# Reworked tail of the tower for the last chunk: the MLP head spread over seven PSUM banks, with an early first layer and evacuation shared by the Scalar and Vector engines

A Trainium2 kernel in raw Bass, reviewed for correctness before it was run.

## The reference

~~~python
import numpy as np
import jax
import jax.numpy as jnp
def _softmax(x, axis=-1):
    return jax.nn.softmax(x, axis=axis)
def _gelu(x):
    return jax.nn.gelu(x, approximate=True)
def _silu(x):
    return jax.nn.silu(x)
def _sigmoid(x):
    return jax.nn.sigmoid(x)
def _layernorm(x, axis=-1, eps=1e-05):
    m = jnp.mean(x, axis=axis, keepdims=True)
    v = jnp.var(x, axis=axis, keepdims=True)
    return (x - m) / jnp.sqrt(v + eps)
def _scatter_add(tgt, idx, src, axis=0):
    return tgt.at[idx].add(src)
def _segment_sum(src, seg, n):
    return jax.ops.segment_sum(src, seg, n)
kernel_name = 'mk_dlrm_tower_d1_rec_r8_5de726'
def setup_inputs(seed: int=0):
    np.random.seed(seed)
    _w = jnp.asarray
    def _rec_inputs():
        import jax
        import jax.numpy as jnp
        _tk = jax.random.key(seed)
        dense_ctx = jax.random.normal(jax.random.fold_in(_tk, 190), (1024, 16), jnp.float32)
        ids = jnp.stack([jax.random.randint(jax.random.fold_in(_tk, 200 + f), (1024,), 0, v, jnp.int32) for f, v in enumerate([125000, 125000, 12500, 1250, 1000, 1000, 12500, 1000, 1250, 1250, 125000, 12500, 1250, 1000, 12500, 1250, 1250, 1250, 1000, 1250, 1250, 1250, 1250, 1000, 1000, 1000, 1250, 12500, 12500, 1250, 12500, 1250])], axis=1)
        tbl_0 = 0.05 * jax.random.normal(jax.random.fold_in(_tk, 500 + 0), (125000, 64), jnp.float32)
        tbl_1 = 0.05 * jax.random.normal(jax.random.fold_in(_tk, 500 + 1), (125000, 64), jnp.float32)
        tbl_2 = 0.05 * jax.random.normal(jax.random.fold_in(_tk, 500 + 2), (12500, 64), jnp.float32)
        tbl_3 = 0.05 * jax.random.normal(jax.random.fold_in(_tk, 500 + 3), (1250, 64), jnp.float32)
        tbl_4 = 0.05 * jax.random.normal(jax.random.fold_in(_tk, 500 + 4), (1000, 64), jnp.float32)
        tbl_5 = 0.05 * jax.random.normal(jax.random.fold_in(_tk, 500 + 5), (1000, 64), jnp.float32)
        tbl_6 = 0.05 * jax.random.normal(jax.random.fold_in(_tk, 500 + 6), (12500, 64), jnp.float32)
        tbl_7 = 0.05 * jax.random.normal(jax.random.fold_in(_tk, 500 + 7), (1000, 64), jnp.float32)
        tbl_8 = 0.05 * jax.random.normal(jax.random.fold_in(_tk, 500 + 8), (1250, 64), jnp.float32)
        tbl_9 = 0.05 * jax.random.normal(jax.random.fold_in(_tk, 500 + 9), (1250, 64), jnp.float32)
        tbl_10 = 0.05 * jax.random.normal(jax.random.fold_in(_tk, 500 + 10), (125000, 64), jnp.float32)
        tbl_11 = 0.05 * jax.random.normal(jax.random.fold_in(_tk, 500 + 11), (12500, 64), jnp.float32)
        tbl_12 = 0.05 * jax.random.normal(jax.random.fold_in(_tk, 500 + 12), (1250, 64), jnp.float32)
        tbl_13 = 0.05 * jax.random.normal(jax.random.fold_in(_tk, 500 + 13), (1000, 64), jnp.float32)
        tbl_14 = 0.05 * jax.random.normal(jax.random.fold_in(_tk, 500 + 14), (12500, 64), jnp.float32)
        tbl_15 = 0.05 * jax.random.normal(jax.random.fold_in(_tk, 500 + 15), (1250, 64), jnp.float32)
        tbl_16 = 0.05 * jax.random.normal(jax.random.fold_in(_tk, 500 + 16), (1250, 64), jnp.float32)
        tbl_17 = 0.05 * jax.random.normal(jax.random.fold_in(_tk, 500 + 17), (1250, 64), jnp.float32)
        tbl_18 = 0.05 * jax.random.normal(jax.random.fold_in(_tk, 500 + 18), (1000, 64), jnp.float32)
        tbl_19 = 0.05 * jax.random.normal(jax.random.fold_in(_tk, 500 + 19), (1250, 64), jnp.float32)
        tbl_20 = 0.05 * jax.random.normal(jax.random.fold_in(_tk, 500 + 20), (1250, 64), jnp.float32)
        tbl_21 = 0.05 * jax.random.normal(jax.random.fold_in(_tk, 500 + 21), (1250, 64), jnp.float32)
        tbl_22 = 0.05 * jax.random.normal(jax.random.fold_in(_tk, 500 + 22), (1250, 64), jnp.float32)
        tbl_23 = 0.05 * jax.random.normal(jax.random.fold_in(_tk, 500 + 23), (1000, 64), jnp.float32)
        tbl_24 = 0.05 * jax.random.normal(jax.random.fold_in(_tk, 500 + 24), (1000, 64), jnp.float32)
        tbl_25 = 0.05 * jax.random.normal(jax.random.fold_in(_tk, 500 + 25), (1000, 64), jnp.float32)
        tbl_26 = 0.05 * jax.random.normal(jax.random.fold_in(_tk, 500 + 26), (1250, 64), jnp.float32)
        tbl_27 = 0.05 * jax.random.normal(jax.random.fold_in(_tk, 500 + 27), (12500, 64), jnp.float32)
        tbl_28 = 0.05 * jax.random.normal(jax.random.fold_in(_tk, 500 + 28), (12500, 64), jnp.float32)
        tbl_29 = 0.05 * jax.random.normal(jax.random.fold_in(_tk, 500 + 29), (1250, 64), jnp.float32)
        tbl_30 = 0.05 * jax.random.normal(jax.random.fold_in(_tk, 500 + 30), (12500, 64), jnp.float32)
        tbl_31 = 0.05 * jax.random.normal(jax.random.fold_in(_tk, 500 + 31), (1250, 64), jnp.float32)
        _rk = jax.random.fold_in(_tk, 7)
        W_top1 = 0.0441942 * jax.random.normal(jax.random.fold_in(_tk, 801), (512, 512), jnp.float32)
        W_top2 = 0.0441942 * jax.random.normal(jax.random.fold_in(_tk, 802), (512, 256), jnp.float32)
        W_top3 = 0.0625 * jax.random.normal(jax.random.fold_in(_tk, 803), (256, 1), jnp.float32)
        b_top1 = jnp.zeros((512,), jnp.float32)
        b_top2 = jnp.zeros((256,), jnp.float32)
        return (dense_ctx, ids, tbl_0, tbl_1, tbl_2, tbl_3, tbl_4, tbl_5, tbl_6, tbl_7, tbl_8, tbl_9, tbl_10, tbl_11, tbl_12, tbl_13, tbl_14, tbl_15, tbl_16, tbl_17, tbl_18, tbl_19, tbl_20, tbl_21, tbl_22, tbl_23, tbl_24, tbl_25, tbl_26, tbl_27, tbl_28, tbl_29, tbl_30, tbl_31, W_top1, b_top1, W_top2, b_top2, W_top3)
    dense_ctx, ids, tbl_0, tbl_1, tbl_2, tbl_3, tbl_4, tbl_5, tbl_6, tbl_7, tbl_8, tbl_9, tbl_10, tbl_11, tbl_12, tbl_13, tbl_14, tbl_15, tbl_16, tbl_17, tbl_18, tbl_19, tbl_20, tbl_21, tbl_22, tbl_23, tbl_24, tbl_25, tbl_26, tbl_27, tbl_28, tbl_29, tbl_30, tbl_31, W_top1, b_top1, W_top2, b_top2, W_top3 = _rec_inputs()
    def _L0_rec_setup():
        import jax, jax.numpy as jnp
        import numpy as np
        B = 256
        NUM_FIELDS = 32
        EMBED = 64
        P = NUM_FIELDS * (NUM_FIELDS - 1) // 2
        _ROW, _COL = np.triu_indices(NUM_FIELDS, k=1)
        ROW_IDX = jnp.asarray(_ROW, dtype=jnp.int32)
        COL_IDX = jnp.asarray(_COL, dtype=jnp.int32)
        key = jax.random.key(seed)
        k1, k2 = jax.random.split(key)
        emb_inputs = jax.random.normal(k1, (B, NUM_FIELDS, EMBED), dtype=jnp.float32)
        fan_in = P * EMBED
        fan_out = EMBED
        std = float(np.sqrt(2.0 / (fan_in + fan_out)))
        kernel = jax.random.normal(k2, (EMBED, P, EMBED), dtype=jnp.float32) * std
        return {'emb_inputs': emb_inputs, 'kernel': kernel}
    _L0_rec_all = _L0_rec_setup()
    _L0_rec_in = {k: v for k, v in _L0_rec_all.items() if k in ('kernel',)}
    del _L0_rec_all
    return {'dense_ctx': dense_ctx, 'ids': ids, 'tbl_0': tbl_0, 'tbl_1': tbl_1, 'tbl_2': tbl_2, 'tbl_3': tbl_3, 'tbl_4': tbl_4, 'tbl_5': tbl_5, 'tbl_6': tbl_6, 'tbl_7': tbl_7, 'tbl_8': tbl_8, 'tbl_9': tbl_9, 'tbl_10': tbl_10, 'tbl_11': tbl_11, 'tbl_12': tbl_12, 'tbl_13': tbl_13, 'tbl_14': tbl_14, 'tbl_15': tbl_15, 'tbl_16': tbl_16, 'tbl_17': tbl_17, 'tbl_18': tbl_18, 'tbl_19': tbl_19, 'tbl_20': tbl_20, 'tbl_21': tbl_21, 'tbl_22': tbl_22, 'tbl_23': tbl_23, 'tbl_24': tbl_24, 'tbl_25': tbl_25, 'tbl_26': tbl_26, 'tbl_27': tbl_27, 'tbl_28': tbl_28, 'tbl_29': tbl_29, 'tbl_30': tbl_30, 'tbl_31': tbl_31, 'W_top1': W_top1, 'b_top1': b_top1, 'W_top2': W_top2, 'b_top2': b_top2, 'W_top3': W_top3, 'L0_rec_kernel': _L0_rec_in['kernel']}
def reference(dense_ctx, ids, tbl_0, tbl_1, tbl_2, tbl_3, tbl_4, tbl_5, tbl_6, tbl_7, tbl_8, tbl_9, tbl_10, tbl_11, tbl_12, tbl_13, tbl_14, tbl_15, tbl_16, tbl_17, tbl_18, tbl_19, tbl_20, tbl_21, tbl_22, tbl_23, tbl_24, tbl_25, tbl_26, tbl_27, tbl_28, tbl_29, tbl_30, tbl_31, W_top1, b_top1, W_top2, b_top2, W_top3, L0_rec_kernel):
    import jax
    import jax.numpy as jnp
    def _L0_rec_ref(emb_inputs, kernel):
        import jax, jax.numpy as jnp
        import numpy as np
        B = 256
        NUM_FIELDS = 32
        EMBED = 64
        P = NUM_FIELDS * (NUM_FIELDS - 1) // 2
        _ROW, _COL = np.triu_indices(NUM_FIELDS, k=1)
        ROW_IDX = jnp.asarray(_ROW, dtype=jnp.int32)
        COL_IDX = jnp.asarray(_COL, dtype=jnp.int32)
        p = emb_inputs[:, ROW_IDX]
        q = emb_inputs[:, COL_IDX]
        return jnp.einsum('bne,hne,bnh->bn', p, kernel, q)
    e = jnp.stack([tbl_0[ids[:, 0]], tbl_1[ids[:, 1]], tbl_2[ids[:, 2]], tbl_3[ids[:, 3]], tbl_4[ids[:, 4]], tbl_5[ids[:, 5]], tbl_6[ids[:, 6]], tbl_7[ids[:, 7]], tbl_8[ids[:, 8]], tbl_9[ids[:, 9]], tbl_10[ids[:, 10]], tbl_11[ids[:, 11]], tbl_12[ids[:, 12]], tbl_13[ids[:, 13]], tbl_14[ids[:, 14]], tbl_15[ids[:, 15]], tbl_16[ids[:, 16]], tbl_17[ids[:, 17]], tbl_18[ids[:, 18]], tbl_19[ids[:, 19]], tbl_20[ids[:, 20]], tbl_21[ids[:, 21]], tbl_22[ids[:, 22]], tbl_23[ids[:, 23]], tbl_24[ids[:, 24]], tbl_25[ids[:, 25]], tbl_26[ids[:, 26]], tbl_27[ids[:, 27]], tbl_28[ids[:, 28]], tbl_29[ids[:, 29]], tbl_30[ids[:, 30]], tbl_31[ids[:, 31]]], axis=1)
    z = _L0_rec_ref(e, L0_rec_kernel)
    z = z.reshape(z.shape[0], -1)
    h = jnp.concatenate([z, dense_ctx], axis=1)
    h = jnp.maximum(h @ W_top1 + b_top1, 0.0)
    h = jnp.maximum(h @ W_top2 + b_top2, 0.0)
    y = h @ W_top3
    return y
_drawn_inputs = setup_inputs
def setup_inputs(seed=0):
    import zlib
    import numpy as np
    out = dict(_drawn_inputs(seed))
    spreads = {'b_top1': (0.0, 0.1), 'b_top2': (0.0, 0.1)}
    factors = {'tbl_0': 8.0,
     'tbl_1': 8.0,
     'tbl_2': 8.0,
     'tbl_3': 8.0,
     'tbl_4': 8.0,
     'tbl_5': 8.0,
     'tbl_6': 8.0,
     'tbl_7': 8.0,
     'tbl_8': 8.0,
     'tbl_9': 8.0,
     'tbl_10': 8.0,
     'tbl_11': 8.0,
     'tbl_12': 8.0,
     'tbl_13': 8.0,
     'tbl_14': 8.0,
     'tbl_15': 8.0,
     'tbl_16': 8.0,
     'tbl_17': 8.0,
     'tbl_18': 8.0,
     'tbl_19': 8.0,
     'tbl_20': 8.0,
     'tbl_21': 8.0,
     'tbl_22': 8.0,
     'tbl_23': 8.0,
     'tbl_24': 8.0,
     'tbl_25': 8.0,
     'tbl_26': 8.0,
     'tbl_27': 8.0,
     'tbl_28': 8.0,
     'tbl_29': 8.0,
     'tbl_30': 8.0,
     'tbl_31': 8.0,
     'L0_rec_kernel': 8.0}
    for name, (base, spread) in spreads.items():
        noise = np.random.default_rng([zlib.crc32(name.encode()), seed]).standard_normal(out[name].shape)
        drawn = base * np.exp(spread * noise) if base else spread * noise
        out[name] = jnp.asarray(drawn.astype(out[name].dtype))
    for name, factor in factors.items():
        out[name] = (out[name] * factor).astype(out[name].dtype)
    return out
~~~

## The kernel before

This version passed the check below.

~~~python
from contextlib import ExitStack
import numpy as np
import concourse.bass as bass
from concourse import mybir
F32 = mybir.dt.float32
I32 = mybir.dt.int32
ALU = mybir.AluOpType
ACT = mybir.ActivationFunctionType
AXIS = mybir.AxisListType
P = 128
BATCH, FIELDS, EMBED, DENSE = 1024, 32, 64, 16
HIDDEN1, HIDDEN2 = 512, 256
CHUNK = 256
CHUNKS = BATCH // CHUNK
CT = CHUNK // P
TILES = BATCH // P
COUPLES = FIELDS // 2
QUADS = FIELDS // 4
NQUAD = CHUNKS * QUADS
MT1, MT2 = HIDDEN1 // P, HIDDEN2 // P
BANK = 512
GROUPS = 4
def part_list():
    parts = []
    for k in range(QUADS):
        parts.append((k, None, None))
        for m in (2 * k, 2 * k + 1):
            parts += [(k, m, 2 * cp) for cp in range(k)]
    return parts
PARTS = part_list()
NPART = len(PARTS)
BATCH_PAIRS = [0, 0, 1, 1, 1, 1, 2, 2]
def unit_list():
    units = []
    for k in range(QUADS):
        own = [n for n in range(NPART) if PARTS[n][0] == k]
        units.append(("inner", own[0], 0))
        couples = [(x, m) for x in range(0, k - 1, 2) for m in range(2)][:BATCH_PAIRS[k]]
        firsts = [own[1 + m * k + x] for x, m in couples]
        batch = [("batch", n, t) for n in firsts for t in range(CT)]
        fields = [("fields", n, 0) for n in own[1:] if n not in firsts and n - 1 not in firsts]
        count = len(batch) + len(fields)
        places = [x * count // len(batch) for x in range(len(batch))]
        units += [batch.pop(0) if x in places else fields.pop(0) for x in range(count)]
    return units
UNITS = unit_list()
NU = len(UNITS)
NUNIT = CHUNKS * NU
FIRST_OF = [u for u in range(NU) if UNITS[u][0] == "inner"]
SUMMED = [u for u in range(NU) if UNITS[u][0] != "batch"]
NS = len(SUMMED)
BATCHED = [u for u in range(NU) if UNITS[u][0] == "batch"]
NB = len(BATCHED)
FIRST_PARTS = [UNITS[u][1] for u in BATCHED if UNITS[u][2] == 0]
BIL_RING, PROD_RING, ROWS_RING, IN_RING = 3, 8, 3, 4
BATCH_UNITS = 4
BATCHES = NS // BATCH_UNITS
GROUP_BATCHES = 32 // BATCH_UNITS
REDUCE_LAG = 3
SUM_LAG = 2
SEL_WIDTH = 30 + 32
K_DMA = 8
def summed_before(u):
    q, r = divmod(u, NU)
    return q * NS + sum(1 for v in SUMMED if v < r)
def batched_before(u):
    q, r = divmod(u, NU)
    return q * NB + sum(1 for v in BATCHED if v < r)
def unit_at(a):
    q, r = divmod(a, NS)
    return q * NU + SUMMED[r]
def block_list():
    blocks = [[], []]
    for k, m, c in PARTS:
        for i in range(2):
            for s in range(2):
                f = 4 * k
                if m is not None:
                    blocks[s].append((2 * m + s, 2 * (c + i), 2 * (c + i) + 1, None, None))
                elif i == 0:
                    blocks[s].append((f + 2 + s, f, f + 1, None, None))
                else:
                    blocks[s].append([(f + 2, f, f + 3, None, None), (f + 1, f, f + 2, None, None)][s])
    return blocks[0] + blocks[1]
BLOCKS = block_list()
NBLK = len(BLOCKS)
LEFT = (128 - 2 * NS) // 2
def slot_row(slot):
    s = slot % 64
    return slot // 64, 32 * (s % 4) + 2 * (s // 4)
def batch_place(first):
    at = FIRST_PARTS.index(first)
    return at // 4, 32 * (at % 4) + 32 - LEFT
def z_row(b, side):
    s, n = divmod(b, 2 * NPART)
    part, i = divmod(n, 2)
    for first in (part, part - 1):
        if first in FIRST_PARTS:
            half, row = batch_place(first)
            return 2 + half, row + 8 * s + 4 * (part - first) + 2 * i + side
    u = [v for v in range(NU) if UNITS[v][:2] in (("inner", part), ("fields", part))][0]
    a = summed_before(u)
    if UNITS[u][0] == "fields":
        bank, row = slot_row(2 * a + s)
        return 2 * bank + i, row + side
    if i == 1 and side != s:
        bank, row = slot_row(2 * a + 1)
        return 2 * bank, row + side
    bank, row = slot_row(2 * a)
    return 2 * bank + (s if i == 0 else 0), row + (side if i == 0 else s)
FREE_ROWS = sorted({(g, r) for g in range(GROUPS) for r in range(P)}
                   - {z_row(b, side) for b in range(NBLK) for side in range(2)})
def dense_of(k, side):
    bank, row = slot_row(2 * summed_before(FIRST_OF[k]) + 1)
    return FREE_ROWS.index((2 * bank + 1, row + side))
def pair_index(i, j):
    return i * (2 * FIELDS - i - 1) // 2 + j - i - 1
def transpose_unit(n):
    q, k = divmod(n, QUADS)
    first = q * NU + FIRST_OF[k]
    return max(first - 4, q * NU + FIRST_OF[k - 1] + 1) if k else max(first - 4, 0)
TRANSPOSED_AT = [[n for n in range(NQUAD) if transpose_unit(n) == u] for u in range(NUNIT)]
def reduce_unit(b):
    return unit_at((b + 1) * BATCH_UNITS - 1) + REDUCE_LAG
REDUCED_AT = {reduce_unit(b): b for b in range(BATCHES * CHUNKS) if reduce_unit(b) < NUNIT}
PIECES = ["l1a", "l1b", "l2", "l3"]
KEPT_BEFORE = [0, 2, 4, 6]
KEPT = 7
HEAD_AT = {reduce_unit((q + 1) * BATCHES + i + 1): (q, i) for q in range(CHUNKS - 1) for i in range(len(PIECES))}
USES = []
for _u in range(NUNIT):
    USES += [("quad", n) for n in TRANSPOSED_AT[_u]] + [("unit", _u)]
BANKS_OF = {use: at % BIL_RING for at, use in enumerate(USES)}
BEFORE = {use: USES[at - BIL_RING] for at, use in enumerate(USES) if at >= BIL_RING}
def interaction_tower(nc, ids, tables, dense_rows, k_blocks, w1, b1, w2, b2, w3, ident, selector, y):
    ctx = ExitStack()
    with ctx:
        def sb(name, shape, dt=F32):
            return ctx.enter_context(nc.sbuf_tensor(name, shape, dt))
        def pb(name, shape):
            return ctx.enter_context(nc.psum_tensor(name, shape, F32))
        def sem(name):
            return ctx.enter_context(nc.semaphore(name))
        ids_sb = sb("ids_sb", [P, TILES, FIELDS], I32)
        ident_sb = sb("ident_sb", [P, P])
        sel_sb = sb("sel_sb", [P, SEL_WIDTH])
        b1_sb = sb("b1_sb", [P, MT1])
        b2_sb = sb("b2_sb", [P, MT2])
        w1_sb = sb("w1_sb", [P, GROUPS, HIDDEN1])
        w2_sb = sb("w2_sb", [P, MT1, HIDDEN2])
        w3_sb = sb("w3_sb", [P, MT2])
        k_sb = sb("k_sb", [P, 2 * NPART, P])
        gathered = sb("gathered", [P, 2, CT, FIELDS * EMBED])
        emb = sb("emb", [P, 2, COUPLES, CHUNK])
        prod = sb("prod", [P, PROD_RING, 2, BANK])
        rows_prod = sb("rows_prod", [P, ROWS_RING, 16, EMBED])
        inner = sb("inner", [P, IN_RING, 2, CHUNK])
        z_rows = sb("z_rows", [P, CT, 2, P])
        z_sb = sb("z_sb", [P, GROUPS, CHUNK])
        h1_sb = sb("h1_sb", [P, MT1, CHUNK])
        h2_sb = sb("h2_sb", [P, MT2, CHUNK])
        y_sb = sb("y_sb", [P, TILES])
        bil = [pb(f"bil{i}", [P, 2, BANK]) for i in range(BIL_RING)]
        z_ps = pb("z_ps", [P, BANK])
        side_ps = pb("side_ps", [P, BANK])
        ids_loaded = sem("ids_loaded")
        consts_loaded = sem("consts_loaded")
        head_loaded = sem("head_loaded")
        k_loaded = [sem(f"k_loaded{k}") for k in range(QUADS)]
        quad_gathered = [sem(f"quad_gathered{i}") for i in range(2 * QUADS)]
        quad_transposed = sem("quad_transposed")
        emb_kept = sem("emb_kept")
        unit_done = sem("unit_done")
        unit_multiplied = sem("unit_multiplied")
        batch_reduced = sem("batch_reduced")
        rows_summed = sem("rows_summed")
        turned = sem("turned")
        rows_cleared = sem("rows_cleared")
        inner_cleared = sem("inner_cleared")
        dense_placed = [sem(f"dense_placed{i}") for i in range(IN_RING)]
        z_copied = sem("z_copied")
        head_done = sem("head_done")
        head_kept = sem("head_kept")
        y_stored = sem("y_stored")
        block = ctx.enter_context(nc.Block())
        def inner_batch(n):
            q, k = divmod(n, QUADS)
            return summed_before(q * NU + FIRST_OF[k]) // BATCH_UNITS
        @block.sync
        def _(sp):
            sp.dma_start(ids_sb[:, :, :], ids.rearrange("(p t) f -> p t f", p=P)).then_inc(ids_loaded, 16)
            def load_k(k):
                for first in range(2 * k * k, 2 * (k + 1) * (k + 1), K_DMA):
                    last = min(first + K_DMA, 2 * (k + 1) * (k + 1))
                    for s in range(2):
                        sp.dma_start(k_sb[s * EMBED:(s + 1) * EMBED, first:last, :].rearrange("p n h -> p (n h)"),
                                     k_blocks[:, (s * 2 * NPART + first) * P:(s * 2 * NPART + last) * P])\
                          .then_inc(k_loaded[k], 16)
            def place_dense(n):
                q, k = divmod(n, QUADS)
                if n < IN_RING:
                    sp.wait_ge(inner_cleared, 1)
                else:
                    sp.wait_ge(batch_reduced, inner_batch(n - IN_RING) + 1)
                for s in range(2):
                    sp.dma_start(inner[s * EMBED:s * EMBED + 1, n % IN_RING, 1, :],
                                 dense_rows[dense_of(k, s):dense_of(k, s) + 1, q * CHUNK:(q + 1) * CHUNK])\
                      .then_inc(dense_placed[n % IN_RING], 16)
            load_k(0)
            sp.dma_start(ident_sb[:, :], ident).then_inc(consts_loaded, 16)
            sp.dma_start(sel_sb[:, :], selector).then_inc(consts_loaded, 16)
            for n in range(IN_RING):
                place_dense(n)
            for k in range(1, 4):
                load_k(k)
            for k in range(4, QUADS):
                sp.wait_ge(emb_kept, k - 3)
                load_k(k)
            sp.dma_start(w1_sb[:, :, :], w1.rearrange("(g p) n -> p g n", p=P)).then_inc(head_loaded, 16)
            sp.dma_start(w2_sb[:, :, :], w2.rearrange("(g p) n -> p g n", p=P)).then_inc(head_loaded, 16)
            sp.dma_start(w3_sb[:, :], w3).then_inc(head_loaded, 16)
            sp.dma_start(b1_sb[:, :], b1).then_inc(head_loaded, 16)
            sp.dma_start(b2_sb[:, :], b2).then_inc(head_loaded, 16)
            for n in range(IN_RING, NQUAD):
                place_dense(n)
            sp.wait_ge(head_kept, CHUNKS * KEPT)
            sp.dma_start(y.rearrange("(p t) o -> p (t o)", p=P), y_sb[:, :]).then_inc(y_stored, 16)
            sp.wait_ge(y_stored, 16)
        @block.gpsimd
        def _(pool):
            pool.wait_ge(ids_loaded, 16)
            for n in range(NQUAD):
                q, k = divmod(n, QUADS)
                if q >= 2 and k == 0:
                    pool.wait_ge(unit_multiplied, (q - 1) * NU)
                for f in range(4):
                    for t in range(CT):
                        field = 4 * k + f
                        pool.indirect_dma_start(
                            gathered[:, q % 2, t, field * EMBED:(field + 1) * EMBED], None, tables[field],
                            bass.IndirectOffsetOnAxis(ap=ids_sb[:, q * CT + t, field:field + 1], axis=0),
                        ).then_inc(quad_gathered[n % (2 * QUADS)], 16)
        @block.scalar
        def _(act):
            def sum_rows(u):
                q, (_, part, t) = u // NU, UNITS[u % NU]
                v = batched_before(u)
                act.wait_ge(unit_multiplied, u + 1)
                if v == 0:
                    act.wait_ge(rows_cleared, 1)
                elif v % NB == 0:
                    act.wait_ge(turned, q)
                half, col = batch_place(part)
                for x in range(16):
                    row = rows_prod[:, v % ROWS_RING, x, :]
                    last = act.activation(row, row, ACT.Copy, accum_out=z_rows[:, t, half, col + x:col + x + 1])
                last.then_inc(rows_summed, 1)
            def copy_z(q, bank):
                if bank == 0:
                    act.wait_ge(batch_reduced, q * BATCHES + GROUP_BATCHES)
                    if q:
                        act.wait_ge(head_done, (q - 1) * len(PIECES) + 2)
                else:
                    act.wait_ge(turned, q + 1)
                act.activation(z_sb[:, 2 * bank:2 * bank + 2, :].rearrange("p g b -> p (g b)"), z_ps[:, :],
                               ACT.Copy).then_inc(z_copied, 1)
            def keep_head(q, i, bank):
                act.wait_ge(head_done, q * len(PIECES) + i + 1)
                if PIECES[i] in ("l1a", "l1b"):
                    for j in range(2):
                        n = 2 * i + j
                        act.activation(h1_sb[:, n, :], bank[:, j * CHUNK:(j + 1) * CHUNK], ACT.Relu,
                                       bias=b1_sb[:, n:n + 1]).then_inc(head_kept, 1)
                elif PIECES[i] == "l2":
                    for n in range(MT2):
                        act.activation(h2_sb[:, n, :], bank[:, n * CHUNK:(n + 1) * CHUNK], ACT.Relu,
                                       bias=b2_sb[:, n:n + 1]).then_inc(head_kept, 1)
                else:
                    act.activation(y_sb[:, q * CT:(q + 1) * CT], bank[:, 0:CT], ACT.Copy).then_inc(head_kept, 1)
            for u in range(NUNIT):
                if u >= SUM_LAG and UNITS[(u - SUM_LAG) % NU][0] == "batch":
                    sum_rows(u - SUM_LAG)
                if u in REDUCED_AT:
                    q, b = divmod(REDUCED_AT[u], BATCHES)
                    if b in (GROUP_BATCHES - 1, BATCHES - 1):
                        copy_z(q, b // GROUP_BATCHES)
                if u == min(HEAD_AT):
                    act.wait_ge(head_loaded, 16 * 5)
                if u in HEAD_AT:
                    keep_head(*HEAD_AT[u], side_ps)
            for u in range(NUNIT - SUM_LAG, NUNIT):
                if UNITS[u % NU][0] == "batch":
                    sum_rows(u)
            copy_z(CHUNKS - 1, 1)
            for i in range(len(PIECES)):
                keep_head(CHUNKS - 1, i, bil[i % BIL_RING][:, 0, :])
        @block.vector
        def _(dve):
            def keep_quad(n):
                q, k = divmod(n, QUADS)
                dve.wait_ge(quad_transposed, n + 1)
                banks = bil[BANKS_OF["quad", n]][:, :, 0:CHUNK].rearrange("p s (x b) -> p x s b", b=EMBED)
                out = emb[:, q % 2, 2 * k:2 * k + 2, :].rearrange("p c b -> p (c b)")
                out = out.rearrange("p (x s b) -> p x s b", s=2, b=EMBED)
                dve.tensor_copy(out, banks).then_inc(emb_kept, 1)
            def multiply(u):
                q, (kind, part, t) = u // NU, UNITS[u % NU]
                k, m, c = PARTS[part]
                x_y, e = bil[BANKS_OF["unit", u]], emb[:, q % 2, :, :]
                dve.wait_ge(unit_done, u + 1)
                if kind == "batch":
                    v = batched_before(u)
                    if v >= ROWS_RING:
                        dve.wait_ge(rows_summed, v - ROWS_RING + 1)
                    row = gathered[:, q % 2, t, 2 * c * EMBED:(2 * c + 8) * EMBED].unsqueeze(1)
                    dve.tensor_tensor(rows_prod[:, v % ROWS_RING, :, :].rearrange("p (j x) h -> p j (x h)", j=2),
                                      x_y[:, :, :], row.to_broadcast([P, 2, BANK]), ALU.mult).then_inc(unit_multiplied, 1)
                    return
                a = summed_before(u)
                out = prod[:, a % PROD_RING, :, :]
                if a >= PROD_RING:
                    dve.wait_ge(batch_reduced, (a - PROD_RING) // BATCH_UNITS + 1)
                if kind == "fields":
                    both = e[:, c:c + 2, :].rearrange("p c b -> p (c b)").unsqueeze(1)
                    dve.tensor_tensor(out, x_y[:, :, :], both.to_broadcast([P, 2, BANK]), ALU.mult)\
                       .then_inc(unit_multiplied, 1)
                    return
                n = q * QUADS + k
                a, b = 2 * k, 2 * k + 1
                if n >= IN_RING:
                    dve.wait_ge(batch_reduced, inner_batch(n - IN_RING) + 1)
                dve.tensor_tensor(out[:, 0, :].rearrange("p (j b) -> p j b", j=2), x_y[:, :, 0:CHUNK],
                                  e[:, a:a + 1, :].to_broadcast([P, 2, CHUNK]), ALU.mult)
                dve.tensor_tensor(inner[EMBED:P, n % IN_RING, 0, :], x_y[EMBED:P, 0, CHUNK:BANK],
                                  e[EMBED:P, b, :], ALU.mult)
                dve.tensor_tensor(inner[0:EMBED, n % IN_RING, 0, :], x_y[0:EMBED, 1, CHUNK:BANK],
                                  e[0:EMBED, a, :], ALU.mult).then_inc(unit_multiplied, 1)
            dve.memset(inner[:, :, 1, :], 0.0).then_inc(inner_cleared, 1)
            dve.memset(z_rows[:, :, :, :], 0.0).then_inc(rows_cleared, 1)
            for u in range(NUNIT):
                for n in TRANSPOSED_AT[u]:
                    keep_quad(n)
                multiply(u)
        @block.tensor
        def _(pe):
            def wait_banks(use):
                kind, at = BEFORE.get(use, (None, 0))
                if kind == "unit":
                    pe.wait_ge(unit_multiplied, at + 1)
                elif kind == "quad":
                    pe.wait_ge(emb_kept, at + 1)
            def transpose_quad(n):
                q, k = divmod(n, QUADS)
                pe.wait_ge(quad_gathered[n % (2 * QUADS)], 16 * 4 * CT * (q // 2 + 1))
                wait_banks(("quad", n))
                for c in range(2):
                    for t in range(CT):
                        for s in range(2):
                            rows = slice(s * EMBED, (s + 1) * EMBED)
                            at = (c * CT + t) * EMBED
                            last = pe.transpose(bil[BANKS_OF["quad", n]][:, s, at:at + EMBED],
                                                gathered[rows, q % 2, t, (2 * k + c) * P:(2 * k + c + 1) * P],
                                                ident_sb[rows, rows])
                last.then_inc(quad_transposed, 1)
            def bilinear(u):
                q, (kind, part, t) = u // NU, UNITS[u % NU]
                k, m, c = PARTS[part]
                if kind == "inner":
                    if q == 0:
                        pe.wait_ge(k_loaded[k], 32 * -(-(4 * k + 2) // K_DMA))
                    pe.wait_ge(emb_kept, q * QUADS + k + 1)
                wait_banks(("unit", u))
                out, e = bil[BANKS_OF["unit", u]], emb[:, q % 2, :, :]
                if kind == "batch":
                    for s in range(2):
                        rows = slice(s * EMBED, (s + 1) * EMBED)
                        last = pe.matmul(out[:, s, :], e[rows, m, t * P:(t + 1) * P],
                                         k_sb[rows, 2 * part:2 * part + 4, :].rearrange("p n h -> p (n h)"),
                                         start=True, stop=True)
                    last.then_inc(unit_done, 1)
                    return
                for i in range(2):
                    n = 2 * part + i
                    for s in range(2):
                        rows = slice(s * EMBED, (s + 1) * EMBED)
                        if kind == "fields":
                            j = m
                        elif i == 0:
                            j = 2 * k + 1
                        else:
                            j = 2 * k + 1 if s == 0 else 2 * k
                        last = pe.matmul(out[:, s, i * CHUNK:(i + 1) * CHUNK], k_sb[rows, n, :], e[rows, j, :],
                                         start=True, stop=True)
                last.then_inc(unit_done, 1)
            def reduce_batch(b):
                pe.wait_ge(unit_multiplied, unit_at((b + 1) * BATCH_UNITS - 1) + 1)
                q, r = divmod(b, BATCHES)
                if b and r % GROUP_BATCHES == 0:
                    pe.wait_ge(z_copied, 2 * q + r // GROUP_BATCHES)
                for a in range(b * BATCH_UNITS, (b + 1) * BATCH_UNITS):
                    u = unit_at(a)
                    q, (kind, part, _) = u // NU, UNITS[u % NU]
                    for i in range(2):
                        bank, row = slot_row(2 * (a % NS) + i)
                        col, r = row // 32, row % 32
                        moving = prod[:, a % PROD_RING, i, :]
                        if kind == "inner" and i == 1:
                            n = q * QUADS + PARTS[part][0]
                            pe.wait_ge(dense_placed[n % IN_RING], 32 * (n // IN_RING + 1))
                            moving = inner[:, n % IN_RING, :, :].rearrange("p h b -> p (h b)")
                        last = pe.matmul(z_ps[32 * col:32 * (col + 1), :], sel_sb[:, 30 - r:62 - r], moving,
                                         start=r == 0, stop=bank == 0 and r == 30, tile_position=(0, 32 * col))
                last.then_inc(batch_reduced, 1)
                if (b + 1) % BATCHES == 0:
                    turn(b // BATCHES)
            def turn(q):
                pe.wait_ge(rows_summed, (q + 1) * NB)
                for t in range(CT):
                    for half in range(2):
                        at = half * CHUNK + t * P
                        for c in range(4):
                            rows = slice(32 * c, 32 * (c + 1))
                            last = pe.matmul(z_ps[rows, at:at + P], z_rows[:, t, half, rows], ident_sb[:, :],
                                             start=False, stop=t == CT - 1 and half == 1, tile_position=(0, 32 * c))
                last.then_inc(turned, 1)
            def head(q, i, bank):
                if PIECES[i] in ("l1a", "l1b"):
                    pe.wait_ge(z_copied, 2 * q + 2)
                    for j in range(2):
                        n = 2 * i + j
                        for g in range(GROUPS):
                            last = pe.matmul(bank[:, j * CHUNK:(j + 1) * CHUNK], w1_sb[:, g, n * P:(n + 1) * P],
                                             z_sb[:, g, :], start=g == 0, stop=g == GROUPS - 1)
                elif PIECES[i] == "l2":
                    for n in range(MT2):
                        for g in range(MT1):
                            last = pe.matmul(bank[:, n * CHUNK:(n + 1) * CHUNK], w2_sb[:, g, n * P:(n + 1) * P],
                                             h1_sb[:, g, :], start=g == 0, stop=g == MT1 - 1)
                else:
                    for t in range(CT):
                        for g in range(MT2):
                            last = pe.matmul(bank[:, t:t + 1], h2_sb[:, g, t * P:(t + 1) * P], w3_sb[:, g:g + 1],
                                             start=g == 0, stop=g == MT2 - 1)
                last.then_inc(head_done, 1)
            def side_head(u):
                q, i = HEAD_AT[u]
                if u == min(HEAD_AT):
                    pe.wait_ge(head_loaded, 16 * 5)
                if q or i:
                    pe.wait_ge(head_kept, q * KEPT + KEPT_BEFORE[i])
                head(q, i, side_ps)
            pe.wait_ge(consts_loaded, 32)
            for u in range(NUNIT):
                for n in TRANSPOSED_AT[u]:
                    transpose_quad(n)
                bilinear(u)
                if u in REDUCED_AT:
                    reduce_batch(REDUCED_AT[u])
                if u in HEAD_AT:
                    side_head(u)
            last = CHUNKS - 1
            for b in range(BATCHES * CHUNKS):
                if reduce_unit(b) >= NUNIT:
                    reduce_batch(b)
            pe.wait_ge(unit_multiplied, NUNIT)
            for i in range(len(PIECES)):
                pe.wait_ge(head_kept, last * KEPT + KEPT_BEFORE[0 if PIECES[i] == "l1b" else i])
                head(last, i, bil[i % BIL_RING][:, 0, :])
def kernel(**inputs):
    import concourse.bacc as bacc
    from concourse.bass_utils import run_bass_kernel_spmd
    get = {k: np.asarray(v) for k, v in inputs.items()}
    k = get["L0_rec_kernel"]
    k_blocks = np.empty((EMBED, NBLK, 2, EMBED), k.dtype)
    order = np.full((GROUPS, P), -1, np.int64)
    for b, (j, above, below, _, _) in enumerate(BLOCKS):
        for s, i in enumerate((above, below)):
            pair = pair_index(min(i, j), max(i, j))
            k_blocks[:, b, s] = k[:, pair] if i < j else k[:, pair].T
            order[z_row(b, s)] = pair
    order[order < 0] = FIELDS * (FIELDS - 1) // 2 + np.arange(DENSE)
    selector = np.zeros((P, SEL_WIDTH), np.float32)
    for s in range(2):
        selector[s * EMBED:(s + 1) * EMBED, SEL_WIDTH - 32 + s] = 1.0
    dense = get["dense_ctx"].reshape(P, TILES, DENSE).transpose(2, 1, 0).reshape(DENSE, BATCH)
    arrays = {
        "ids": get["ids"],
        "dense_rows": dense,
        "k_blocks": k_blocks.reshape(EMBED, -1),
        "w1": get["W_top1"][order.ravel()],
        "b1": get["b_top1"].reshape(MT1, P).T,
        "w2": get["W_top2"],
        "b2": get["b_top2"].reshape(MT2, P).T,
        "w3": get["W_top3"].reshape(MT2, P).T,
        "ident": np.eye(P, dtype=np.float32),
        "selector": selector,
    }
    arrays |= {f"tbl_{f}": get[f"tbl_{f}"] for f in range(FIELDS)}
    arrays = {f"in_{name}": np.ascontiguousarray(a) for name, a in arrays.items()}
    nc = bacc.Bacc("TRN2", target_bir_lowering=False, num_devices=1)
    aps = {name[3:]: nc.dram_tensor(name, a.shape, mybir.dt.from_np(a.dtype), kind="ExternalInput").ap()
           for name, a in arrays.items()}
    y = nc.dram_tensor("out_y", (BATCH, 1), F32, kind="ExternalOutput").ap()
    tables = [aps.pop(f"tbl_{f}") for f in range(FIELDS)]
    interaction_tower(nc, tables=tables, y=y, **aps)
    r = run_bass_kernel_spmd(nc, [arrays], core_ids=[0])
    return r.results[0]["out_y"]
~~~

## The change

After the last chunk's bilinear units there is nothing left to hide the MLP head behind, so the change shortens that tail. The first layer's matmuls over z groups 0 and 1 are issued before the last reduction batch and the turn, each 128-wide output block in its own PSUM bank taken from `side_ps` and the banks of the last three units. Groups 2 and 3 finish each block once the second z copy lands. Bias and Relu are split between ScalarE (even blocks) and VectorE (odd blocks, as add then max), and the second layer starts on each hidden block as soon as that block is kept.

~~~diff
--- before.py
+++ after.py
@@ -125,8 +125,9 @@
 REDUCED_AT = {reduce_unit(b): b for b in range(BATCHES * CHUNKS) if reduce_unit(b) < NUNIT}
 PIECES = ["l1a", "l1b", "l2", "l3"]
 KEPT_BEFORE = [0, 2, 4, 6]
 KEPT = 7
+LAST_KEPT = 4
 HEAD_AT = {reduce_unit((q + 1) * BATCHES + i + 1): (q, i) for q in range(CHUNKS - 1) for i in range(len(PIECES))}
 USES = []
 for _u in range(NUNIT):
     USES += [("quad", n) for n in TRANSPOSED_AT[_u]] + [("unit", _u)]
@@ -180,9 +181,12 @@
         dense_placed = [sem(f"dense_placed{i}") for i in range(IN_RING)]
         z_copied = sem("z_copied")
         head_done = sem("head_done")
         head_kept = sem("head_kept")
+        vector_kept = sem("vector_kept")
         y_stored = sem("y_stored")
+        last_pairs = [bil[BANKS_OF["unit", u]] for u in range(NUNIT - 3, NUNIT)]
+        last_banks = [side_ps[:, :]] + [pair[:, x, :] for pair in last_pairs for x in range(2)]
         block = ctx.enter_context(nc.Block())
         def inner_batch(n):
             q, k = divmod(n, QUADS)
             return summed_before(q * NU + FIRST_OF[k]) // BATCH_UNITS
@@ -222,9 +226,9 @@
             sp.dma_start(b1_sb[:, :], b1).then_inc(head_loaded, 16)
             sp.dma_start(b2_sb[:, :], b2).then_inc(head_loaded, 16)
             for n in range(IN_RING, NQUAD):
                 place_dense(n)
-            sp.wait_ge(head_kept, CHUNKS * KEPT)
+            sp.wait_ge(head_kept, (CHUNKS - 1) * KEPT + LAST_KEPT)
             sp.dma_start(y.rearrange("(p t) o -> p (t o)", p=P), y_sb[:, :]).then_inc(y_stored, 16)
             sp.wait_ge(y_stored, 16)
         @block.gpsimd
         def _(pool):
@@ -291,10 +295,17 @@
             for u in range(NUNIT - SUM_LAG, NUNIT):
                 if UNITS[u % NU][0] == "batch":
                     sum_rows(u)
             copy_z(CHUNKS - 1, 1)
-            for i in range(len(PIECES)):
-                keep_head(CHUNKS - 1, i, bil[i % BIL_RING][:, 0, :])
+            done = (CHUNKS - 1) * len(PIECES)
+            for n in (0, 2):
+                act.wait_ge(head_done, done + n + 1)
+                act.activation(h1_sb[:, n, :], last_banks[n][:, 0:CHUNK], ACT.Relu, bias=b1_sb[:, n:n + 1])\
+                   .then_inc(head_kept, 1)
+            act.wait_ge(head_done, done + MT1 + 1)
+            act.activation(h2_sb[:, 0, :], last_banks[MT1][:, 0:CHUNK], ACT.Relu, bias=b2_sb[:, 0:1]).then_inc(head_kept, 1)
+            act.wait_ge(head_done, done + MT1 + MT2 + 1)
+            act.activation(y_sb[:, (CHUNKS - 1) * CT:TILES], last_banks[MT1 + MT2][:, 0:CT], ACT.Copy).then_inc(head_kept, 1)
         @block.vector
         def _(dve):
             def keep_quad(n):
                 q, k = divmod(n, QUADS)
@@ -340,8 +351,16 @@
             for u in range(NUNIT):
                 for n in TRANSPOSED_AT[u]:
                     keep_quad(n)
                 multiply(u)
+            done = (CHUNKS - 1) * len(PIECES)
+            for n in (1, 3):
+                dve.wait_ge(head_done, done + n + 1)
+                dve.tensor_scalar(h1_sb[:, n, :], last_banks[n][:, 0:CHUNK], b1_sb[:, n:n + 1], 0.0, ALU.add, ALU.max)\
+                   .then_inc(vector_kept, 1)
+            dve.wait_ge(head_done, done + MT1 + 2)
+            dve.tensor_scalar(h2_sb[:, 1, :], last_banks[MT1 + 1][:, 0:CHUNK], b2_sb[:, 1:2], 0.0, ALU.add, ALU.max)\
+               .then_inc(vector_kept, 1)
         @block.tensor
         def _(pe):
             def wait_banks(use):
                 kind, at = BEFORE.get(use, (None, 0))
@@ -457,16 +476,44 @@
                 if u in REDUCED_AT:
                     reduce_batch(REDUCED_AT[u])
                 if u in HEAD_AT:
                     side_head(u)
-            last = CHUNKS - 1
+            q = CHUNKS - 1
+            def first_layer(n, g):
+                return pe.matmul(last_banks[n][:, 0:CHUNK], w1_sb[:, g, n * P:(n + 1) * P], z_sb[:, g, :],
+                                 start=g == 0, stop=g == GROUPS - 1)
+            pe.wait_ge(z_copied, 2 * q + 1)
+            pe.wait_ge(head_kept, q * KEPT)
+            for n in range(MT1):
+                if n:
+                    pe.wait_ge(unit_multiplied, NUNIT - 2 + (n - 1) // 2)
+                for g in range(2):
+                    first_layer(n, g)
             for b in range(BATCHES * CHUNKS):
                 if reduce_unit(b) >= NUNIT:
                     reduce_batch(b)
+            pe.wait_ge(z_copied, 2 * q + 2)
+            for n in range(MT1):
+                first_layer(n, 2)
+                first_layer(n, 3).then_inc(head_done, 1)
             pe.wait_ge(unit_multiplied, NUNIT)
-            for i in range(len(PIECES)):
-                pe.wait_ge(head_kept, last * KEPT + KEPT_BEFORE[0 if PIECES[i] == "l1b" else i])
-                head(last, i, bil[i % BIL_RING][:, 0, :])
+            for g in range(MT1):
+                if g % 2 == 0:
+                    pe.wait_ge(head_kept, q * KEPT + g // 2 + 1)
+                else:
+                    pe.wait_ge(vector_kept, g // 2 + 1)
+                for n in range(MT2):
+                    second = pe.matmul(last_banks[MT1 + n][:, 0:CHUNK], w2_sb[:, g, n * P:(n + 1) * P], h1_sb[:, g, :],
+                                       start=g == 0, stop=g == MT1 - 1)
+                    if g == MT1 - 1:
+                        second.then_inc(head_done, 1)
+            pe.wait_ge(head_kept, q * KEPT + MT1 // 2 + 1)
+            pe.wait_ge(vector_kept, MT1 // 2 + 1)
+            for t in range(CT):
+                for g in range(MT2):
+                    third = pe.matmul(last_banks[MT1 + MT2][:, t:t + 1], h2_sb[:, g, t * P:(t + 1) * P], w3_sb[:, g:g + 1],
+                                      start=g == 0, stop=g == MT2 - 1)
+            third.then_inc(head_done, 1)
 def kernel(**inputs):
     import concourse.bacc as bacc
     from concourse.bass_utils import run_bass_kernel_spmd
     get = {k: np.asarray(v) for k, v in inputs.items()}
~~~

## The check

The check is the build for the chip, then a run in the instruction-level simulator with its race detector on. The run must end, and the outputs must be finite and agree with the reference within bounds. The ways it can end:

A. it passes
B. a data race: two accesses to the same memory (SBUF, PSUM or DRAM) that nothing orders, a PSUM bank conflict among them
C. a semaphore race: a wait that different increments can meet, or an increment or clear that is not ordered with a wait and can change what the wait sees
D. deadlock or hang: instructions wait on each other for ever, whether the build finds the cycle, the simulator stops, or the run times out
E. NaN or inf turns up in an output or on the way
F. wrong values: finite, but they differ from the reference by more than the check allows
G. a read of memory that was never written or still holds another tile's data, or an access out of bounds
H. the build refuses the kernel: no space, an operand or instruction that the hardware rules do not allow, or a check of the builder such as low-precision accumulation
I. the chip stops the program with an error

## The review, before the run

Constants: `NU` = 64, `NS` = 48, `NB` = 16, `NUNIT` = 256, `BATCHES` = 12. Quad k contributes 1+2k units, so `FIRST_OF[7]` = 49. The last chunk's last four batch units sit at 242, 245, 249 and 252, and units 253–255 are all "fields".

**Deadlock from the earlier PE waits.** PE now waits for `unit_multiplied` 254 and 255 before the leftover `reduce_batch` calls. VectorE's units 253–255 have a = 189–191 and wait for `batch_reduced` ≥ (a-8)//4+1 = 46, which is batch 45.
- `reduce_unit(45)` = 192+52+3 = 247 and `reduce_unit(46)` = 192+58+3 = 253, both inside the main loop. Only batch 47 (258) is left over, and no multiply depends on it.
- ScalarE sums the last batch unit, 252, at its iteration 254, so it needs nothing from PE's tail. `copy_z(3, 1)` waits for `turned` 4, which follows batch 47. No cycle.

**Bank reuse.** The last transposes are issued at unit 237, so units 253, 254 and 255 are the last three entries of `USES` and hold three distinct `bil` tensors.
- `last_banks[1]` and `[2]` belong to unit 253. The wait `NUNIT - 2 + (n - 1) // 2` gives 254, which covers it.
- `[3]` belongs to unit 254, and its wait is 255. `[4]` to `[6]` are written after `pe.wait_ge(unit_multiplied, NUNIT)`.
- `side_ps` is guarded by `pe.wait_ge(head_kept, q * KEPT)` = 21, the whole of chunk 2's head.

**PSUM conflicts and written-bits.** Each `bil` is two 2 KiB banks, and with `z_ps` and `side_ps` that makes eight. Every open first-layer group has its own bank. Between its g=1 and g=2 matmuls PE writes only `z_ps` and the other groups' banks, so no other `start` clears its bits. ScalarE and VectorE read different banks from each other and from those PE is writing; pair 254 is shared only as two separate banks. The third layer's second `start` shares a bank with a finished column, as before, and `start` clears bits, not data.

**z_sb.** `z_copied` ≥ 7 means groups 0 and 1 of chunk 3 are in place. The later copy writes groups 2 and 3 only, and PE waits for 8 before reading them. Chunk 2's readers are closed by the `head_done` wait in `copy_z(3, 0)`.

**Semaphore counts.**
- `head_done`: 12 before the tail, then 13–16 (first layer), 17 and 18 (second), 19 (third). ScalarE waits for 13, 15, 17, 19; VectorE for 14, 16, 18. All match the block each reads.
- `head_kept`: 21, then 22, 23 (h1 blocks 0, 2), 24 (h2 block 0), 25 (y). PE waits for 22, 23, 24; SP waits for 21 + `LAST_KEPT` = 25.
- `vector_kept`: 1, 2, 3 against waits of 1, 2, 3.
- Each of these semaphores has one incrementing engine.

**h1_sb, h2_sb.** The two engines write disjoint blocks. Chunk 2's PE reads and ScalarE writes precede the tail's `head_done` increments through PE, so VectorE's writes are ordered after them.

**Least trusted place.** VectorE reads `b1_sb` and `b2_sb` without its own `head_loaded` wait. PE waited for all 80 before its first head, and VectorE waits for PE's later `head_done`, so the order is transitive. The passing version already relies on that shape: VectorE reads `gathered` in batch units with only PE's `quad_gathered` wait followed by `unit_done`.

**Operands and numerics.** `tensor_scalar` takes one fp32 PSUM tensor, a [P, 1] SBUF scalar and an immediate, and writes SBUF, which is legal. max(x+b, 0) equals Relu with bias. The sums over g keep their order. No shape exceeds a bank.

Chances: A 91%, B 3%, C 1%, D 1%, E 0.5%, F 1%, G 0.5%, H 1.5%, I 0.5%.
Forecast: A

## The result

The version passed the check. It also gave the right result on a Trainium2 chip.

## Which parts matter

Each of these was run through the same check:

- the change without its part at lines 344 to 344 (from `@block.tensor`) of the kernel before: deadlocked ("DeadlockException: Deadlock detected! / simulate(): machine quiescent with 31 timeline(s) still parked — deadlock: /   core 0 I-201: parked on SemWait { wait: SyncWait { sync_type: semaphore, id: 142, ant_name: Some("head_kept"), wait_mode: sem_ge_imm, wait_value: Some(25), wait_reg: None }, receive_overhead_ns: 0 }")
- the change without its part at lines 461 to 468 (from `last = CHUNKS - 1`) of the kernel before: deadlocked ("DeadlockException: Deadlock detected! / simulate(): machine quiescent with 45 timeline(s) still parked — deadlock: /   core 0 I-201: parked on SemWait { wait: SyncWait { sync_type: semaphore, id: 142, ant_name: Some("head_kept"), wait_mode: sem_ge_imm, wait_value: Some(25), wait_reg: None }, receive_overhead_ns: 0 }")

## Why

The version passed the check and gave the right result on a chip, so what follows explains a pass. The two runs with a part left out show which count chain the tail rests on.

**The three engines' tail counts.** The tail starts from `head_done` = 12 and `head_kept` = 21, since chunk 2's head runs during chunk 3's units.
- PE raises `head_done` to 13–16 with `first_layer(n, 3).then_inc(head_done, 1)`. The second layer raises it to 17 and 18, and the third to 19.
- ScalarE waits for 13, 15, 17 and 19, and raises `head_kept` to 22–25.
- VectorE waits for 14, 16 and 18, and raises `vector_kept` to 1–3.
- SP waits for `(CHUNKS - 1) * KEPT + LAST_KEPT` = 25.

**Run without the VectorE tail.** PE issues the first layer and passes `head_kept` 22. It then stops at `pe.wait_ge(vector_kept, g // 2 + 1)` for g = 1, because nothing increments that semaphore. Its increment of `head_done` to 17 comes later in code order. ScalarE reaches `head_kept` 23 and waits for 17. SP is the only waiter for 25 in this variant, which is the wait the message prints.

**Run with the old PE tail kept.** The old loop raises `head_done` only to 14 for its two first-layer pieces. Before "l2" it waits for `head_kept` 21 + 4 = 25. ScalarE has added one (22) and waits for `head_done` 15, and VectorE waits for 16. PE would reach 15 only after its own wait, so the cycle closes. Neither the new VectorE tail nor the new PE tail can therefore be left out alone. ScalarE's counts belong to the same chain, but no run left out its part.

**Banks of the last units.** After the main loop PE has waited for `unit_multiplied` up to 253 only, through `wait_banks` of unit 255. `last_banks[1]` and `[2]` are the pair of unit 253, so `pe.wait_ge(unit_multiplied, NUNIT - 2 + (n - 1) // 2)` at 254 does real work. At n = 3 it gives 255, which covers the pair of unit 254. The pair of unit 255 is written only after the wait for `NUNIT`. One less in that expression would let PE write a bank while VectorE may still read it for `multiply` (not run).

**Waits moved ahead of the last reduction.** Only batch 47 is left for the tail, since `reduce_unit(47)` = 258. VectorE's last unit needs batch 45, which PE issues at unit 247. PE can therefore wait for 254 and 255 first without holding back anything VectorE needs.

**Early first layer.** `z_copied` 7 covers z groups 0 and 1. PE had already waited for 7 in `reduce_batch(44)`, so the tail's line repeats an order that holds. The wait for 8 before groups 2 and 3 is not implied earlier. Without it PE could read `z_sb` before the second copy (not run).

**Open accumulations.** Four first-layer groups stay open across `reduce_batch` and `turn`. Each has its own bank, and those two calls write only `z_ps`. Two of them in one bank would break: per the Trainium skill's page "PSUM — Partial Sum Buffer", the second group's first matmul clears the first group's written-bits over the whole bank, so the first group's next matmul overwrites its partial sum (not run).

**Not settled.** No run isolates a single wait, the choice of banks or `LAST_KEPT`. Nothing printed shows whether the tail became faster.

## On a chip

Here the chip was tried, and the result printed above says the output was right. The check's race detector counts a PSUM bank conflict among its races, and the version passed it. Such a conflict matters on a chip because the Trainium skill's page "PSUM — Partial Sum Buffer" says the hardware does not arbitrate that but raises an error and may return wrong data. In the tail the code keeps ScalarE's head reads (banks 0, 2, 4, 6 of `last_banks`) and VectorE's (1, 3, 5) in separate banks, and each of these reads comes after PE's increment for that bank.

## The review in hindsight

The forecast of A was right. Two steps decided it.

The first was putting numbers on the waits and increments of the tail's three head semaphores: `head_done` 13–19, `head_kept` 22–25, `vector_kept` 1–3. The two runs with a part left out deadlocked where those counts fail to close, which supports that table.

The second was checking whether PE's new waits for `unit_multiplied` 254 and 255, now ahead of the leftover `reduce_batch`, could hold back VectorE. Finding that VectorE's last units need only batch 45, issued at unit 247, closed that suspicion from the code.

The least trusted place, VectorE reading `b1_sb` without its own load wait, was closed by the chain from PE's `head_loaded` wait through `head_done`, and the race detector raised nothing there.

One detail the review leaves out: the `z_copied` 7 wait repeats an order PE already has from `reduce_batch(44)`, while the `unit_multiplied` 254 wait is new and, by the code, needed.

## What to carry to other kernels

When a tail is split over more engines, write one table of every semaphore's value with its waits and increments in code order, and update all engines together: leaving out either the VectorE part or the PE part here made a deadlock. When a wait moves ahead of work that others depend on, find the last piece of that work they need and show it was issued earlier. Give each accumulation group that stays open while another group opens with `start` its own PSUM bank or its own quadrant of the bank, because such a first matmul of another group in the same bank and quadrant clears its written-bits.
